# A change to a kernel

A Trainium2 kernel in raw Bass. Each change is traced through the code before it is run; then its result is given, and at the end why.

## The inputs

From the reference program:

~~~python
kernel_name = 'mk_vit_tower_cls_d1_tok_img512_r4_df463e'
~~~

The reference program's inputs, by name, type and shape:

~~~text
x: float32 [16, 1, 128, 128]
cls_tok: float32 [1, 1, 128]
L0_tok_W1_w: float32 [128, 256]
L0_tok_W1_b: float32 [128]
L0_tok_W1_sw: float32 [128, 256]
L0_tok_W1_sb: float32 [128]
L0_tok_W2_w: float32 [128, 256]
L0_tok_W2_b: float32 [128]
L0_tok_W2_sw: float32 [128, 256]
L0_tok_W2_sb: float32 [128]
L0_tok_W3_w: float32 [128, 128]
L0_tok_W3_b: float32 [128]
L0_tok_eps_in1: float32 [256]
L0_tok_eps_out1: float32 [128]
L0_tok_eps_in2: float32 [256]
L0_tok_eps_out2: float32 [128]
L0_attn_w_qkv: float32 [128, 384]
L0_attn_w_out: float32 [128, 128]
L0_attn_b_out: float32 [128]
L0_attn_norm_g: float32 [1, 8, 1, 1]
L0_attn_norm_b: float32 [1, 8, 1, 1]
L0_ffn_router_w: float32 [128, 8]
L0_ffn_w1: float32 [8, 128, 512]
L0_ffn_b1: float32 [8, 512]
L0_ffn_w2: float32 [8, 512, 128]
L0_ffn_b2: float32 [8, 128]
L0_ffn_gamma: float32 [8, 128]
L0_ffn_beta: float32 [8, 128]
~~~

## The kernel

This version passes the check below. Parts that the changes do not touch are left out, as marked.

~~~python
import math
from contextlib import ExitStack
import numpy as np
import concourse.bass as bass
from concourse import mybir
F32 = mybir.dt.float32
I32 = mybir.dt.int32
U32 = mybir.dt.uint32
ALU = mybir.AluOpType
ACT = mybir.ActivationFunctionType
AX = mybir.AxisListType
P = 128
IMAGES, SIDE, PATCH = 16, 128, 16
GRID = SIDE // PATCH
PATCHES = GRID * GRID
TOKENS = IMAGES * PATCHES
FEATURES = PATCH * PATCH
HALVES = FEATURES // P
TILES = TOKENS // P
CLS = TILES // 2
NT = TILES + 1
BANK = 512
CHUNKS = TOKENS // BANK
CT = TILES // CHUNKS
HEADS, HD = 8, 16
HP = HEADS // 2
KEYS = PATCHES + 1
GROUPS = 4
VW = 2 * HD + 2
GT = TILES // GROUPS
# ... lines 31 to 33 left out
CHUNK_AT = [0, CLS + 1]
ROUTED = [(0, CLS + 1), (CLS + 1, CLS + 1 + CT // 2), (CLS + 1 + CT // 2, NT)]
PARTS = len(ROUTED)
PART_AT, PART_T = [0, CLS + 1, CLS + 1 + CT // 2], [CT, CT // 2, CT // 2]
PATCH_TILE = [0, CT, CT + CT // 2]
# ... lines 39 to 47 left out
NW, AHEAD, FIRST_ROWS, ROW_SEMS = 10, 5, 8, 16
# ... lines 49 to 54 left out
def columns(spec):
    at, found = 0, {}
# ... lines 57 to 62 left out
def vit_tower(nc, patches, noise, body, b1, w1b1, w2, gb2, out):
    ctx = ExitStack()
    with ctx:
        def sb(name, shape, dtype=F32):
            return ctx.enter_context(nc.sbuf_tensor(name, shape, dtype))
        def sem(name):
            return ctx.enter_context(nc.semaphore(name))
        rows = nc.dram_tensor("rows", (EXPERTS * SEG * P, ROW), F32, kind="Internal").ap()
        back = nc.dram_tensor("back", (P * K * NT, P), F32, kind="Internal").ap()
        pack = nc.dram_tensor("pack", (P, EXPERTS, PACK), F32, kind="Internal").ap()
        xT_oT = sb("xT_oT", [P, CHUNKS * HALVES * BANK])
        xT = xT_oT[:, :].rearrange("p (c h n) -> p c h n", c=CHUNKS, h=HALVES)
# ... lines 75 to 86 left out
        D = sb("D", [P, GROUPS, HP, GI, PATCHES])
        SQ = sb("SQ", [P, GROUPS, HP, GI, PATCHES])
# ... lines 89 to 96 left out
        last_parts = sb("last_parts", [P, 4 * TOKENS])
        r_sb = last_parts[:, 0:TOKENS]
        gn_sb = last_parts[:, TOKENS:2 * TOKENS]
        gT = sb("gT", [P, TOKENS])
# ... lines 101 to 107 stand in the diff
        rstd = sb("rstd", [P, NT])
        e_base = sb("e_base", [P, NT])
        ln_eps = sb("ln_eps", [P, 2])
        xn = sb("xn", [P, NT, P])
        xsT = sb("xsT", [P, IMAGES, 2, PATCHES])
        qT = sb("qT", [P, IMAGES, PATCHES])
        kTm = sb("kTm", [P, IMAGES, 2, PATCHES])
        vb = sb("vb", [P, IMAGES, HP, VW])
# ... lines 116 to 120 left out
        after = sb("after", [P, PATCHES])
        after_raw = sb("after_raw", [P, PATCHES])
# ... lines 123 to 127 left out
        tab = sb("tab", [P, P])
        E1 = NT * EXPERTS
        mu = sb("mu", [P, GROUPS, GT * HP, 2])
        m2 = sb("m2", [P, GROUPS, GT * HP, 2])
        ss = sb("ss", [P, GROUPS, GT * HP, 2])
        sd = sb("sd", [P, GROUPS, GT * HP, 2])
        rs = sb("rs", [P, GROUPS, GT * HP, 2])
        rg = sb("rg", [P, GROUPS, GT * HP, 2])
        mg = sb("mg", [P, GROUPS, GT * HP, 2])
        cf = sb("cf", [P, GROUPS, GT * HP, 2])
        att_eps = sb("att_eps", [P, 1])
        normed = [sb(f"normed{b}", [P, GT * P]) for b in range(2)]
        shifted = [sb(f"shifted{b}", [P, GT * P]) for b in range(2)]
        mixed = [sb(f"mixed{b}", [P, GT, P]) for b in range(2)]
        oT = xT_oT[:, 0:TOKENS]
        acc = sb("acc", [P, NT, P])
        x2k = sb("x2k", [P, NT, K, ROW])
# ... lines 145 to 155 left out
        beta_sel = sb("beta_sel", [P, NT, P])
# ... lines 157 to 180 left out
        gate_k = sb("gate_k", [P, K, NT, EXPERTS])
        gate = sb("gate", [P, NT, EXPERTS])
        gateT = sb("gateT", [P, P])
        moe_eps = sb("moe_eps", [P, 1])
# ... lines 185 to 191 stand in the diff
        GROUP_AT = [CHUNK_AT[g // 2] + GT * (g % 2) for g in range(GROUPS)]
        LN2_TILES = [(CLS, CLS + 1)] + [(a, a + GT) for a in GROUP_AT]
        D_flat = D[:, :, :, :, :].rearrange("p g h i k -> p (g h i k)")
        packed = [(D_flat, last_parts)[b % 2][:, b // 2 * PACK:(b // 2 + 1) * PACK] for b in range(NW)]
# ... lines 196 to 209 left out
        ps = ctx.enter_context(nc.psum_tensor("ps", [P, 8, BANK], F32))
# ... lines 211 to 213 left out
        def bd(name, rows=P):
            a, b = BODY_AT[name]
            return body_sb[0:rows, a:b]
# ... lines 217 to 219 left out
        ident = bd("ident")
        factors_in, noise_in, body_in, patches_in = sem("factors_in"), [sem("noise_in0"), sem("noise_in1")], sem("body_in"), [sem("patches_in0"), sem("patches_in1")]
        back_blank = sem("back_blank")
        w2_loaded, blank_set, rows_blank = sem("w2_loaded"), sem("blank_set"), sem("rows_blank")
        f_parts, f_done, w_done, b_done = sem("f_parts"), sem("f_done"), sem("w_done"), sem("b_done")
        f_abs_done = sem("f_abs_done")
        consts_set, pow_const = sem("consts_set"), sem("pow_const")
        gate_ps, inner_ps = sem("gate_ps"), sem("inner_ps")
# ... lines 228 to 234 stand in the diff
        q_done, k_done, v_done, cls_done = sem("q_done"), sem("k_done"), sem("v_done"), sem("cls_done")
        neg_set, vb_zero, pick_zero, after_iota, after_set, tab_set = (
            sem("neg_set"), sem("vb_zero"), sem("pick_zero"), sem("after_iota"), sem("after_set"), sem("tab_set"))
        head_set, head_row = sem("head_set"), sem("head_row")
        scores_ps, D_done, squared, o_ps, sums_ps, vsum_ps = (
            sem("scores_ps"), sem("D_done"), sem("squared"), sem("o_ps"), sem("sums_ps"), sem("vsum_ps"))
        head_steps, ss_done, sd_done, mixed_done, oT_ps, oT_done = (
            sem("head_steps"), sem("ss_done"), sem("sd_done"), sem("mixed_done"), sem("oT_ps"), sem("oT_done"))
        proj_ps, acc_done = sem("proj_ps"), sem("acc_done")
# ... lines 244 to 248 left out
        dlt_done, exp_gate, den_done, gate_set = sem("dlt_done"), sem("exp_gate"), sem("den_done"), sem("gate_set")
# ... lines 250 to 252 left out
        gate_k_done, gates_done = sem("gate_k_done"), sem("gates_done")
        gateT_ps, gateT_done, beta_sel_done, beta_ps, base_done = (
            sem("gateT_ps"), sem("gateT_done"), sem("beta_sel_done"), sem("beta_ps"), sem("base_done"))
# ... lines 256 to 270 left out
        def store_stripe(queue, n, b):
            queue.dma_start(out[4 * n + b:4 * (n + 1):2, 1:KEYS, :].rearrange("t r d -> r t d"),
                            acc[PATCHES * b:PATCHES * (b + 1), PIECE_AT[n]:PIECE_AT[n] + 2, :]).then_inc(stored, 16)
# ... lines 274 to 287 left out
        def _(sp):
# ... lines 289 to 292 left out
            sp.dma_start(body_sb[:, :], body).then_inc(body_in, 16)
# ... lines 294 to 299 left out
            sp.dma_start(back.rearrange("(p k t) d -> p k t d", k=K, t=NT)[:, :, CLS, :], blank[:, 0:K, 0:P]).then_inc(back_blank, 16)
            sp.dma_start(pack[:, :, 0:HIDDEN + FT], w1b1).then_inc(packed_up, 16)
            sp.dma_start(pack[:, :, HIDDEN + FT:PACK],
                         gb2.rearrange("e g d -> e (g d)").unsqueeze(0).to_broadcast([P, EXPERTS, 2 * P])).then_inc(packed_up, 16)
# ... lines 304 to 307 left out
            sp.wait_ge(gate_set, 1)
            sp.wait_ge(x2_twice, 1)
            for k in range(K):
                row_k = sp.value_load(row_at[0:1, k, CLS:CLS + 1], min_val=0, max_val=EXPERTS * SEG * P - 1)
                sp.dma_start(rows[bass.ds(row_k, 1), :], x2k[0:1, CLS, k, :]).then_inc(cls_dispatched, 16)
# ... lines 313 to 329 left out
            for n in range(len(PIECES)):
                sp.wait_ge(both_added, n + 1)
                store_stripe(sp, n, 0)
                if n == 1:
                    sp.dma_start(out[:, 0:1, :].rearrange("t r d -> r t d"),
                                 acc[0:1, CLS:CLS + 1, :].to_broadcast([1, IMAGES, P])).then_inc(stored, 16)
            sp.wait_ge(stored, 16 * (2 * len(PIECES) + 1))
        @block.gpsimd
        def _(pool):
            nc.gpsimd.memset(e_base[:, :], math.e).then_inc(pow_const, 1)
            nc.gpsimd.iota(after_raw[:, :], [[1, PATCHES]], 0, -1, allow_small_or_imprecise_dtypes=True).then_inc(after_iota, 1)
            nc.gpsimd.iota(n_raw[:, :], [[0, 1]], 2, 1, allow_small_or_imprecise_dtypes=True).then_inc(after_iota, 1)
            nc.gpsimd.memset(vb[:, :, :, :], 0.0).then_inc(vb_zero, 1)
# ... lines 343 to 350 left out
            for c in range(PARTS):
                nc.gpsimd.memset(keep[c][:, :, :], 1.0).then_inc(upto_set, 1)
            pool.wait_ge(upto_set, 2 + PARTS)
            nc.gpsimd.tensor_scalar(upto[:, :], upto[:, :], 0.0, -1.0, ALU.is_gt, ALU.add).then_inc(tables_set, 1)
            for c in range(PARTS):
                nc.gpsimd.memset(keep[c][:, :, 0:1], 0.0).then_inc(tables_set, 1)
# ... lines 357 to 372 stand in the diff
                nc.gpsimd.tensor_tensor(ex[:, a:b], e_base[:, a:b], dlt[:, a:b], ALU.pow).then_inc(exp_gate, 1)
            def dispatch(t, c):
                pool.wait_ge(row_at_done, c + 1)
                pool.wait_ge(gate_set, c + 1)
                pool.wait_ge(x2_twice, c + 1)
                for k in range(K):
                    nc.gpsimd.indirect_dma_start(
                        rows, bass.IndirectOffsetOnAxis(ap=row_at[:, k, t:t + 1], axis=0), x2k[:, t, k, :], None,
                        bounds_check=EXPERTS * SEG * P - 1, oob_is_err=False).then_inc(dispatched, 16)
# ... lines 382 to 384 left out
            dispatch(0, 0)
            dispatch(1, 0)
            dispatch(2, 0)
# ... lines 388 to 395 stand in the diff
            def with_bias(j):
                pool.wait_ge(xg_loaded[j % ROW_SEMS], 16 * (j // ROW_SEMS + 1))
                pool.wait_ge(pack_loaded[j % NW], 16 * (j // NW + 1))
                if j >= 3:
                    pool.wait_ge(y_done, j - 2)
                nc.gpsimd.tensor_tensor(xgb[j % 3][:, :], xg[j][:, 0:P], packed[j % NW][:, HIDDEN + FT + P:PACK],
                                        ALU.add).then_inc(xgb_done, 1)
# ... lines 403 to 414 left out
        def _(act):
# ... lines 416 to 445 left out
            nc.scalar.activation(neg_cls[:, :], ps[:, 7, 0:1], ACT.Copy, scale=-1.0).then_inc(neg_set, 1)
            act.wait_ge(cls_ps, 1)
            nc.scalar.activation(v_cls_b[:, :], ps[:, 7, 2:3], ACT.Copy, scale=bd("b_col")).then_inc(cls_done, 1)
# ... lines 449 to 451 left out
            nc.scalar.activation(v_rep[:, :], ones[:, :], ACT.Copy, scale=v_cls_b[:, 0:1]).then_inc(cls_done, 1)
# ... lines 453 to 458 left out
            def copy_q(c):
                act.wait_ge(q_ps, c + 1)
                act.wait_ge(cls_done, 2)
                nc.scalar.activation(qT[:, 8 * c:8 * (c + 1), :], ps[:, Q_BANK[c], :].rearrange("p (i r) -> p i r", r=PATCHES),
                                     ACT.Identity, bias=q_cls[:, 0:1]).then_inc(q_done, 1)
            def copy_k(c):
                act.wait_ge(k_ps, c + 1)
                for a in range(2):
                    nc.scalar.activation(kTm[:, 8 * c:8 * (c + 1), a, :],
                                         ps[:, K_BANK[c], :].rearrange("p (i r) -> p i r", r=PATCHES), ACT.Copy,
                                         scale=bd("par_scaled")[:, a:a + 1]).then_inc(k_done, 1)
            def copy_v(g):
                act.wait_ge(v_ps, g + 1)
                act.wait_ge(after_set, 8)
                for a in range(2):
                    rows64 = slice(PATCHES * a, PATCHES * (a + 1))
                    nc.scalar.copy(
                        vb[rows64, g * GI:(g + 1) * GI, :, HD * a:HD * (a + 1)].rearrange("p i h d -> p (i h) d"),
                        ps[rows64, V_BANK[g], :].rearrange("p (n e d) -> p n e d", e=2, d=HD)[:, :, a, :]).then_inc(v_done, 1)
# ... lines 478 to 480 left out
            def root(g):
                act.wait_ge(ss_done, g + 1)
                act.wait_ge(zeros_set, 5)
                nc.scalar.activation(sd[:, g, :, :], ss[:, g, :, :], ACT.Sqrt, scale=bd("inv_n"), bias=att_eps[:, 0:1]
                                     ).then_inc(sd_done, 1)
            def copy_oT(g):
                act.wait_ge(oT_ps, g + 1)
                nc.scalar.copy(oT[:, g * GT * P:(g + 1) * GT * P], ps[:, 4 + g % 2, GT * P:2 * GT * P]).then_inc(oT_done, 1)
            def copy_norm2(c):
                a = PATCH_TILE[c] * P
                act.wait_ge(x2T_ps, c + 2)
                nc.scalar.copy(x2T[:, a:a + PART_T[c] * P], ps[:, X2_BANK[c], 0:PART_T[c] * P]).then_inc(x2T_done, 1)
# ... lines 493 to 497 left out
            copy_q(0)
            copy_k(0)
            copy_v(0)
            square(0)
            copy_v(1)
            norm2_deviation(0)
            norm_deviation(2)
            square(1)
# ... lines 506 to 517 stand in the diff
            nc.scalar.copy(x2T_cls[:, :], ps[:, LG_BANK[0], BANK - 1:BANK]).then_inc(x2T_cls_done, 1)
            copy_norm2(0)
            square(2)
            square(3)
            twice(0)
            root(2)
            copy_oT(2)
# ... lines 525 to 535 stand in the diff
            first_tiles = [act.value_load(tile_of[0:1, j:j + 1], min_val=0, max_val=EXPERTS * SEG - 1) for j in range(FIRST_ROWS)]
            for j in range(FIRST_ROWS):
                load_rows(act, j, first_tiles[j])
            def units(j):
# ... lines 540 to 549 left out
            def scaled(j):
                act.wait_ge(u_done, j + 1)
                nc.scalar.activation(z[j], u[j % 2][:, :], ACT.Copy, scale=yg[j % 2][:, 0:1]).then_inc(z_done, 1)
# ... lines 553 to 565 left out
        def _(dve):
# ... lines 567 to 577 left out
            nc.vector.tensor_tensor(f_noise[:, :], f_root[:, :], f_sign[:, :], ALU.mult).then_inc(f_done, 1)
# ... lines 579 to 590 left out
            nc.vector.tensor_tensor(b_noisy[:, :], nz("sb"), fz("eo_col"), ALU.mult).then_inc(f_done, 1)
            dve.wait_ge(f_done, 4)
            nc.vector.tensor_tensor(b_noisy[:, :], b_noisy[:, :], nz("b"), ALU.add).then_inc(b_done, 1)
# ... lines 594 to 596 left out
            for half in range(2):
# ... lines 598 to 602 left out
                nc.vector.memset(vb[rows64, :, :, 2 * HD + half:2 * HD + half + 1], 1.0).then_inc(after_set, 1)
                nc.vector.memset(pick[rows64, half:half + 1], 1.0).then_inc(after_set, 1)
            nc.vector.memset(h[:, CLS, :], 0.0).then_inc(consts_set, 1)
            nc.vector.memset(acc[:, CLS, :], 0.0).then_inc(consts_set, 1)
            def stats(src, sem_done, n, tiles=LN_TILES):
# ... lines 608 to 611 left out
                for t in range(a, b):
                    last = nc.vector.bn_aggr(mv[:, t, :], st[:, t, :])
                last.then_inc(sem_done[1], 1)
            def normalise(dst, src, sd_sem, rstd_sem, out_sem, n, tiles=LN_TILES):
# ... lines 616 to 619 left out
                for t in range(a, b):
                    nc.vector.tensor_scalar(dst[:, t, :], src[:, t, :], mv[:, t, 0:1], rstd[:, t:t + 1],
                                            ALU.subtract, ALU.mult).then_inc(out_sem, 1)
            Q = BANK // 4
            def recip_of(c):
# ... lines 625 to 640 left out
                nc.vector.scalar_tensor_tensor(out=r[:, 2 * Q:4 * Q], in0=n[:, 0:2 * Q], scalar=2.0, in1=inv_pair[:, :],
                                               op0=ALU.add, op1=ALU.mult).then_inc(recip_steps, 1)
                dve.wait_ge(recip_steps, 7 * c + 7)
            def mish_start(c):
# ... lines 645 to 649 left out
                nc.vector.scalar_tensor_tensor(out=n_sb[:, sl], in0=e_sb[:, sl], scalar=2.0, in1=e_sb[:, sl],
                                               op0=ALU.add, op1=ALU.mult).then_inc(mish_dve, 1)
                dve.wait_ge(mish_dve, 3 * c + 2)
                nc.vector.tensor_scalar(m_sb[:, last_half], n_sb[:, last_half], 2.0, None, ALU.add).then_inc(mish_dve, 1)
                dve.wait_ge(mish_dve, 3 * c + 3)
            def mish_end(c):
                sl = slice(c * BANK, (c + 1) * BANK)
                dve.wait_ge(gate_read, c + 1)
                nc.vector.tensor_tensor(gn_sb[:, sl], g_sb[:, sl], n_sb[:, sl], ALU.mult).then_inc(gn_done, 1)
                dve.wait_ge(gn_done, c + 1)
                nc.vector.tensor_tensor(gn_sb[:, sl], gn_sb[:, sl], r_sb[:, sl], ALU.mult).then_inc(gT_done, 1)
                dve.wait_ge(gT_done, 2 * c + 1)
                dve.wait_ge(inner_ps, c + 1)
                nc.vector.scalar_tensor_tensor(out=gT[:, sl], in0=ps[:, 2 * c + 1, :], scalar=b_noisy[:, 1:2],
                                               in1=gn_sb[:, sl], op0=ALU.add, op1=ALU.mult).then_inc(gT_done, 1)
            def embed(c):
                dve.wait_ge(h_ps, c + 1)
                nc.vector.tensor_tensor(h[:, CHUNK_AT[c]:CHUNK_AT[c] + CT, :],
                                        ps[:, 4 + c, :].rearrange("p (t d) -> p t d", d=P),
                                        posb[:, :].unsqueeze(1).to_broadcast([P, CT, P]), ALU.add).then_inc(h_done, 1)
                dve.wait_ge(h_done, c + 1)
                stats(h, (bn1_done, ln_stats), c + 1)
            def evict(g):
                dve.wait_ge(scores_ps, g + 1)
                dve.wait_ge(after_set, 8)
                nc.vector.tensor_tensor(
                    D[:, g, :, :, :], ps[:, 0:HP, 0:GI * PATCHES].rearrange("p h (i k) -> p h i k", k=PATCHES),
                    after[:, :].unsqueeze(1).unsqueeze(1).to_broadcast([P, HP, GI, PATCHES]), ALU.mult).then_inc(D_done, 1)
            def head_sums(g):
# ... lines 679 to 681 left out
                nc.vector.tensor_scalar(mu[:, g, :, :], sums, bd("inv_n"), None, ALU.mult).then_inc(head_steps, 1)
                dve.wait_ge(head_steps, 8 * g + 1)
                nc.vector.tensor_tensor(m2[:, g, :, :], mu[:, g, :, :], sums, ALU.mult).then_inc(head_steps, 1)
                dve.wait_ge(head_steps, 8 * g + 2)
                nc.vector.tensor_tensor(ss[:, g, :, :], squares, m2[:, g, :, :], ALU.subtract).then_inc(ss_done, 1)
            def mix(g):
                b = g % 2
                per_head = [gb_row[:, s, :].rearrange("p (h a) -> p h a", a=2).unsqueeze(1).to_broadcast([P, GT, HP, 2]) for s in range(2)]
                def tiles_of_heads(x):
                    return x[:, g, :, :].rearrange("p (t h) a -> p t h a", h=HP)
                dve.wait_ge(sd_done, g + 1)
                nc.vector.reciprocal(rs[:, g, :, :], sd[:, g, :, :]).then_inc(head_steps, 1)
                dve.wait_ge(head_steps, 8 * g + 3)
                nc.vector.tensor_tensor(tiles_of_heads(rg), tiles_of_heads(rs), per_head[0], ALU.mult).then_inc(head_steps, 1)
                dve.wait_ge(head_steps, 8 * g + 4)
                nc.vector.tensor_tensor(mg[:, g, :, :], mu[:, g, :, :], rg[:, g, :, :], ALU.mult).then_inc(head_steps, 1)
                nc.vector.tensor_tensor(
                    normed[b][:, :].rearrange("p (n a d) -> p n a d", a=2, d=HD),
                    ps[:, 4 + b, 0:GT * HP * VW].rearrange("p (n c) -> p n c", c=VW)[:, :, 0:2 * HD].rearrange(
                        "p n (a d) -> p n a d", d=HD),
                    rg[:, g, :, :].unsqueeze(3).to_broadcast([P, GT * HP, 2, HD]), ALU.mult).then_inc(head_steps, 1)
                dve.wait_ge(head_steps, 8 * g + 5)
                nc.vector.tensor_tensor(tiles_of_heads(cf), per_head[1], tiles_of_heads(mg), ALU.subtract).then_inc(head_steps, 1)
                dve.wait_ge(head_steps, 8 * g + 7)
                dve.wait_ge(vsum_ps, g + 1)
                nc.vector.tensor_tensor(
                    shifted[b][:, :].rearrange("p (n d) -> p n d", d=HD), ps[:, 6 + b, 0:GT * P].rearrange("p (n d) -> p n d", d=HD),
                    cf[:, g, :, :].rearrange("p n a -> p (n a)").unsqueeze(2).to_broadcast([P, GT * HEADS, HD]), ALU.mult
                ).then_inc(head_steps, 1)
                dve.wait_ge(head_steps, 8 * g + 8)
                if g >= 2:
                    dve.wait_ge(oT_ps, g - 1)
                nc.vector.tensor_tensor(mixed[b][:, :, :], normed[b][:, :].rearrange("p (t d) -> p t d", d=P),
                                        shifted[b][:, :].rearrange("p (t d) -> p t d", d=P), ALU.add).then_inc(mixed_done, 1)
            mish_start(0)
            recip_of(0)
            mish_end(0)
# ... lines 719 to 725 stand in the diff
                                        ).then_inc(head_set, 1)
            nc.vector.tensor_tensor(posb[:, :], bd("pos"), bd("b3"), ALU.add).then_inc(consts_set, 1)
            dve.wait_ge(consts_set, 5)
            stats(h, (bn1_done, ln_stats), 0)
            embed(0)
            normalise(xn, h, ln_sd, ln_rstd, xn_done, 0)
            normalise(xn, h, ln_sd, ln_rstd, xn_done, 1)
            mish_start(1)
# ... lines 734 to 740 stand in the diff
            nc.vector.tensor_copy(gb_row[:, :, :], ps[:, 7, 2 * P:2 * P + 2 * HEADS].rearrange("p (s h) -> p s h", s=2)
                                  ).then_inc(head_row, 1)
            dve.wait_ge(acc_done, 1)
            evict(0)
            stats(acc, (bn2_done, ln2_stats), 0)
            embed(1)
# ... lines 747 to 756 stand in the diff
                normalise(x2, acc, ln2_sd, ln2_rstd, x2_done, g + 1, LN2_TILES)
            def choose(c):
                a, b = ROUTED[c]
                n = b - a
                dve.wait_ge(logits_ps, c + 1)
                dve.wait_ge(tables_set, TABLES)
                lo, hi = PART_AT[c], PART_AT[c] + PART_T[c]
                nc.vector.tensor_copy(lg[:, lo:hi, :], ps[:, LG_BANK[c], lo * EXPERTS:hi * EXPERTS].rearrange("p (t e) -> p t e", e=EXPERTS)
                                      ).then_inc(lg_done, 1)
                if c == 0:
                    nc.vector.tensor_copy(lg[:, CLS, :], slot[:, 0:EXPERTS]).then_inc(lg_done, 1)
                    dve.wait_ge(lg_done, 2)
                    nc.vector.tensor_copy(lg[0:1, CLS, :], ps[0:1, LG_BANK[c], CLS * EXPERTS:(CLS + 1) * EXPERTS]).then_inc(lg_done, 1)
                dve.wait_ge(lg_done, 3 + c)
                for t in range(a, b):
                    nc.vector.max(top[:, t, :], lg[:, t, :]).then_inc(topped, 1)
                dve.wait_ge(topped, b)
                nc.vector.tensor_tensor(dlt[:, a:b], top[:, a:b, 1], top[:, a:b, 0], ALU.subtract).then_inc(dlt_done, 1)
                for t in range(a, b):
                    nc.vector.max_index(top_at[:, t, :], top[:, t, :], lg[:, t, :]).then_inc(top_index, 1)
                dve.wait_ge(top_index, b)
                nc.vector.tensor_copy(top_atf[:, a:b, :], top_at[:, a:b, 0:K]).then_inc(top_cast, 1)
            def rank_tables(c):
# ... lines 780 to 782 left out
                for k in range(K):
                    nc.vector.tensor_tensor(hot[:, k, a:b, :], iota[:, a:b, :],
                                            top_atf[:, a:b, k:k + 1].to_broadcast([P, n, EXPERTS]), ALU.is_equal
                                            ).then_inc(hot_done, 1)
                dve.wait_ge(hot_done, [2, 5, 7][c])
                if c == 0:
                    nc.vector.tensor_scalar(hot[:, :, CLS, :], hot[:, :, CLS, :], ident[:, 0:1], None, ALU.mult).then_inc(hot_done, 1)
# ... lines 790 to 796 left out
            def gates(c):
                a, b = ROUTED[c]
                dve.wait_ge(exp_gate, c + 1)
                nc.vector.tensor_scalar(den[:, a:b], ex[:, a:b], 1.0, None, ALU.add).then_inc(den_done, 1)
                dve.wait_ge(den_done, 2 * c + 1)
                nc.vector.reciprocal(x2k[:, a:b, 0, P + 1], den[:, a:b]).then_inc(den_done, 1)
                dve.wait_ge(den_done, 2 * c + 2)
                nc.vector.tensor_tensor(x2k[:, a:b, 1, P + 1], ex[:, a:b], x2k[:, a:b, 0, P + 1], ALU.mult).then_inc(gate_set, 1)
            def places(c):
# ... lines 806 to 808 left out
                nc.vector.tensor_tensor(place[:, a:b, :], ps[:, RANK_BANK[c], 0:EXPERTS * n].rearrange("p (e t) -> p t e", t=n),
                                        seg_at[:, :].unsqueeze(1).to_broadcast([P, n, EXPERTS]), ALU.add).then_inc(place_done, 1)
# ... lines 811 to 815 left out
                nc.vector.tensor_reduce(place_k[:, :, a:b], hot_place[:, :, a:b, :], AX.X, ALU.add).then_inc(place_k_done, 1)
                dve.wait_ge(place_k_done, 2 * c + 2)
                nc.vector.tensor_scalar(row_at[:, :, a:b], place_k[:, :, a:b], float(NOWHERE), None, ALU.add).then_inc(row_at_done, 1)
            def slot_tiles():
                def step(n):
                    dve.wait_ge(count_steps, n)
                dve.wait_ge(place_ps, PARTS + 1)
                nc.vector.tensor_tensor(over[:, :, :], ps[:, COUNT_BANK, 0:EXPERTS].unsqueeze(2).to_broadcast([P, EXPERTS, NT]),
                                        thr[:, :].unsqueeze(1).to_broadcast([P, EXPERTS, NT]), ALU.is_gt).then_inc(count_steps, 1)
                step(1)
                nc.vector.tensor_reduce(tiles_of[:, :], over[:, :, :], AX.X, ALU.add).then_inc(count_steps, 1)
                step(2)
                nc.vector.tensor_tensor_scan(tiles_upto[:, :], ones[:, 0:EXPERTS], tiles_of[:, :], 0.0, ALU.mult, ALU.add
                                             ).then_inc(count_steps, 1)
                nc.vector.tensor_scalar(spare[:, :], tiles_of[:, :], -1.0, float(SEG), ALU.mult, ALU.add).then_inc(count_steps, 1)
                step(4)
                nc.vector.tensor_tensor(past[:, :, :], slot[:, :].unsqueeze(2).to_broadcast([P, SLOTS, EXPERTS - 1]),
                                        tiles_upto[:, 0:EXPERTS - 1].unsqueeze(1).to_broadcast([P, SLOTS, EXPERTS - 1]), ALU.is_ge
                                        ).then_inc(count_steps, 1)
                step(5)
                nc.vector.tensor_reduce(expert_f[:, :], past[:, :, :], AX.X, ALU.add).then_inc(count_steps, 1)
                nc.vector.tensor_tensor(skipped[:, :, :], past[:, :, :],
                                        spare[:, 0:EXPERTS - 1].unsqueeze(1).to_broadcast([P, SLOTS, EXPERTS - 1]), ALU.mult
                                        ).then_inc(count_steps, 1)
                step(7)
                nc.vector.tensor_copy(expert_of[:, 0:SLOTS], expert_f[:, :]).then_inc(slots_done, 1)
                nc.vector.tensor_reduce(tile_f[:, :], skipped[:, :, :], AX.X, ALU.add).then_inc(count_steps, 1)
                step(8)
                nc.vector.tensor_tensor(tile_f[:, :], tile_f[:, :], slot[:, :], ALU.add).then_inc(count_steps, 1)
                step(9)
                nc.vector.tensor_scalar(tile_of[:, 0:SLOTS], tile_f[:, :], float(EXPERTS * SEG - 1), None, ALU.min).then_inc(slots_done, 1)
            evict(1)
            normalise(x2, acc, ln2_sd, ln2_rstd, x2_done, 0)
            normalise(xn, h, ln_sd, ln_rstd, xn_done, 2)
            head_sums(0)
            mix(0)
            head_sums(1)
            mix(1)
            residual_sums(0)
            normalise_group(0)
            residual_sums(1)
            normalise_group(1)
            evict(2)
            evict(3)
# ... lines 860 to 883 stand in the diff
            dve.wait_ge(gate_k_done, 2)
            nc.vector.tensor_tensor(gate[:, :, :], gate_k[:, 0, :, :], gate_k[:, 1, :, :], ALU.add).then_inc(gates_done, 1)
            dve.wait_ge(beta_ps, 1)
            for c in range(CHUNKS):
                at = CHUNK_AT[c]
                nc.vector.tensor_tensor(acc[:, at:at + CT, :], acc[:, at:at + CT, :],
                                        ps[:, [1, 2][c], :].rearrange("p (t d) -> p t d", d=P), ALU.add).then_inc(base_done, 1)
            nc.vector.tensor_tensor(acc[0:1, CLS, :], acc[0:1, CLS, :], ps[0:1, 5, 0:P], ALU.add).then_inc(base_done, 1)
# ... lines 892 to 894 left out
            def statistics(j):
                dve.wait_ge(y_ps, j + 1)
                dve.wait_ge(xgb_done, j + 1)
                nc.vector.tensor_tensor(y[j % 2][:, :], ps[:, 6 + j % 2, 0:P], xgb[j % 3][:, :], ALU.add).then_inc(y_done, 1)
# ... lines 899 to 902 left out
            def weighted(j):
# ... lines 904 to 906 left out
                nc.vector.scalar_tensor_tensor(out=u[j % 2][:, :], in0=y[j % 2][:, :], scalar=ymv[j % 2][:, 0:1],
                                               in1=packed[j % NW][:, HIDDEN + FT:HIDDEN + FT + P], op0=ALU.subtract, op1=ALU.mult
# ... lines 909 to 913 left out
                nc.vector.tensor_tensor(yg[j % 2][:, :], yrs[j % 2][:, :], xg[j][:, P + 1:P + 2], ALU.mult).then_inc(u_done, 1)
# ... lines 915 to 923 left out
            for n, (a, b) in enumerate(PIECES):
                dve.wait_ge(back_in[n], 16)
                nc.vector.tensor_tensor(acc[:, a:b, :], acc[:, a:b, :], back_sb[:, 0, a:b, :], ALU.add).then_inc(first_added, 1)
                dve.wait_ge(first_added, n + 1)
                nc.vector.tensor_tensor(acc[:, a:b, :], acc[:, a:b, :], back_sb[:, 1, a:b, :], ALU.add).then_inc(both_added, 1)
        @block.tensor
        def _(pe):
            mm = nc.tensor.matmul
            def project(c, k, done):
                for half in range(HALVES):
                    last = mm(ps[:, 2 * c + k, :], w_noisy[:, 2 * k + half, :], xT[:, c, half, :],
                              start=(half == 0), stop=(half == HALVES - 1))
                last.then_inc(done, 1)
# ... lines 937 to 947 left out
            def keep_warm(n, bank):
                for _ in range(n):
                    mm(ps[:, bank, 0:P], zeros[:, :], zeros[:, :], start=True, stop=True)
            def class_token():
                pe.wait_ge(body_in, 16)
                pe.wait_ge(xn_done, 1)
                nc.tensor.transpose(ps[:, 7, 0:1], xn[0:1, CLS, :], ident[0:1, 0:1]).then_inc(xnT_ps, 1)
# ... lines 955 to 957 left out
                mm(ps[:, 7, 2:3], bd("wv"), xnT_cls[:, :], start=True, stop=True).then_inc(cls_ps, 1)
# ... lines 959 to 965 left out
            def embed(c):
                pe.wait_ge(body_in, 16)
                pe.wait_ge(gT_done, 2 * (c + 1))
                for t in range(CT * c, CT * (c + 1)):
                    last = mm(ps[:, 4 + c, (t % CT) * P:(t % CT + 1) * P], gT[:, t * P:(t + 1) * P], bd("w3T"),
                              start=True, stop=True)
                last.then_inc(h_ps, 1)
            def cls_column():
                pe.wait_ge(x2_done, 1)
                pe.wait_ge(acc_done, 3)
                nc.tensor.transpose(ps[:, LG_BANK[0], BANK - 1:BANK], x2[0:1, CLS, :], ident[0:1, 0:1]).then_inc(x2T_ps, 1)
            def turn_norm(c):
                if c == 1:
                    pe.wait_ge(D_done, 2)
                for t in range(CT * c, CT * (c + 1)):
                    pe.wait_ge(xn_done, t + 2)
                    last = nc.tensor.transpose(ps[:, XN_BANK[c], (t % CT) * P:(t % CT + 1) * P], xn[:, CHUNK_AT[c] + t % CT, :], ident)
                last.then_inc(xnT_ps, 1)
            def q_and_k(c):
                pe.wait_ge(xnT_done, c + 2)
                pe.wait_ge(*[(gT_done, 2), (D_done, 2)][c])
                cols = xsT[:, 8 * c:8 * (c + 1), 0, :]
                mm(ps[:, Q_BANK[c], :], bd("wq"), cols, start=True, stop=True).then_inc(q_ps, 1)
                mm(ps[:, K_BANK[c], :], bd("wk"), cols, start=True, stop=True).then_inc(k_ps, 1)
            def values(g):
                if g == 1:
                    pe.wait_ge(tab_set, 1)
                    pe.wait_ge(head_row, 1)
                if g >= 2:
                    pe.wait_ge(D_done, 2)
                pe.wait_ge(xnT_done, g // 2 + 2)
                for i in range(GI):
                    last = mm(ps[:, V_BANK[g], i * P:(i + 1) * P],
                              xsT[:, GI * g + i, :, :].rearrange("p a r -> p (a r)"), bd("wv"), start=True, stop=True)
                last.then_inc(v_ps, 1)
            def scores(g):
# ... lines 1002 to 1009 left out
                for i in range(GI):
                    n = GI * g + i
                    for h_ in range(HP):
                        rows = slice(32 * h_, 32 * (h_ + 1))
                        last = mm(ps[:, h_, i * PATCHES:(i + 1) * PATCHES], kTm[rows, n, :, :], qT[rows, n, :],
                                  start=True, stop=True)
                last.then_inc(scores_ps, 1)
            def sum_values(g):
                pe.wait_ge(after_set, 8)
                pe.wait_ge(v_done, 2 * (g + 1))
                if g >= 2:
                    pe.wait_ge(acc_done, g)
                if g == 3:
# ... lines 1023 to 1031 stand in the diff
                if g == 3:
                    pe.wait_ge(x2T_done, 1)
                if g >= 2:
                    pe.wait_ge(oT_done, g - 1)
                for i in range(GI):
                    n = GI * g + i
                    for h_ in range(HP):
                        at = (i // 2 * HP + h_) * VW
                        last = mm(ps[PATCHES * (i % 2):PATCHES * (i % 2 + 1), 4 + g % 2, at:at + VW], D[:, g, h_, i, :], vb[:, n, h_, :],
                                  start=True, stop=True)
                last.then_inc(o_ps, 1)
            def sum_squares(g):
                pe.wait_ge(squared, g + 1)
                for i in range(GI):
                    for h_ in range(HP):
                        at = GT * HP * VW + (i // 2 * HP + h_) * 2
                        last = mm(ps[PATCHES * (i % 2):PATCHES * (i % 2 + 1), 4 + g % 2, at:at + 2], SQ[:, g, h_, i, :], pick[:, :],
                                  start=True, stop=True)
                last.then_inc(sums_ps, 1)
            def turn_mixed(g):
                pe.wait_ge(mixed_done, g + 1)
                for t in range(GT):
                    last = nc.tensor.transpose(ps[:, 4 + g % 2, (GT + t) * P:(GT + t + 1) * P], mixed[g % 2][:, t, :], ident)
                last.then_inc(oT_ps, 1)
            def output(g):
# ... lines 1057 to 1063 stand in the diff
                    pe.wait_ge(oT_done, 2)
                else:
                    pe.wait_ge(D_done, GROUPS)
                for i in range(PART_T[c]):
                    t = PART_AT[c] + i
                    pe.wait_ge(x2_done, PATCH_TILE[c] + i + 2)
                    last = nc.tensor.transpose(ps[:, X2_BANK[c], i * P:(i + 1) * P], x2[:, t, :], ident)
                last.then_inc(x2T_ps, 1)
            def route(c):
                pe.wait_ge(x2T_done, c + 1)
                pe.wait_ge(x2T_cls_done, 1)
                for i in range(PART_T[c]):
                    t = PART_AT[c] + i
                    at = (PATCH_TILE[c] + i) * P
                    last = mm(ps[:, LG_BANK[c], t * EXPERTS:(t + 1) * EXPERTS], x2T[:, at:at + P], bd("router"), start=True, stop=True)
                if c == 0:
                    last = mm(ps[0:1, LG_BANK[c], CLS * EXPERTS:(CLS + 1) * EXPERTS], x2T_cls[:, :], bd("router"), start=True, stop=True)
                last.then_inc(logits_ps, 1)
            def rank(c):
# ... lines 1083 to 1088 left out
                for p in range(c):
                    pe.wait_ge(upto_done, p + 1)
                    mm(to, ones[:, :], upto_tile[p][:, :, ROUTED[p][1] - ROUTED[p][0] - 1:ROUTED[p][1] - ROUTED[p][0]].to_broadcast([P, EXPERTS, n]),
                       start=(p == 0), stop=False)
                pe.wait_ge(chosen_done, c + 1)
                mm(to, upto[:, :], chosen[c][:, :, :].rearrange("p e t -> p (e t)"), start=(c == 0), stop=False)
                pe.wait_ge(upto_done, c + 1)
                mm(to, ones[:, :], upto_tile[c][:, :, :].rearrange("p e t -> p (e t)"), start=False, stop=True).then_inc(place_ps, 1)
            keep_warm(KEEP_WARM[0], 6)
            embed(0)
            keep_warm(KEEP_WARM[1], 6)
# ... lines 1100 to 1102 left out
            q_and_k(0)
            values(0)
            scores(0)
            embed(1)
            values(1)
            scores(1)
            weigh(0)
            sum_values(0)
            sum_squares(0)
            weigh(1)
# ... lines 1113 to 1125 stand in the diff
            turn_norm2(0)
            scores(3)
            route(0)
            weigh(2)
# ... lines 1130 to 1144 left out
            for c in range(PARTS):
                last = mm(ps[:, COUNT_BANK, 0:EXPERTS], ones[:, :], upto_tile[c][:, :, ROUTED[c][1] - ROUTED[c][0] - 1],
                          start=(c == 0), stop=(c == PARTS - 1))
            last.then_inc(place_ps, 1)
            pe.wait_ge(gates_done, 1)
            nc.tensor.transpose(ps[0:E1, GATE_BANK, 0:P], gate[:, :, :].rearrange("p t e -> p (t e)"), ident).then_inc(gateT_ps, 1)
            pe.wait_ge(gateT_done, 1)
            pe.wait_ge(beta_sel_done, 1)
            for c in range(CHUNKS):
                mm(ps[:, [1, 2][c], :], gateT[0:E1, :], beta_sel[0:E1, CHUNK_AT[c]:CHUNK_AT[c] + CT, :].rearrange("p t d -> p (t d)"),
                   start=True, stop=True)
            mm(ps[0:1, 5, 0:P], gateT[0:E1, 0:1], beta_sel[0:E1, CLS, :], start=True, stop=True).then_inc(beta_ps, 1)
            def turn_slots(j):
# ... lines 1158 to 1160 left out
                nc.tensor.transpose(ps[:, j % 2, 0:P], xg[j][:, 0:P], ident).then_inc(xgT_ps, 1)
            def first_product(j):
# ... lines 1163 to 1166 left out
                for f in range(FT):
                    last = mm(ps[:, 2 + 2 * (j % 2) + f // 2, f % 2 * P:(f % 2 + 1) * P], packed[j % NW][:, f * P:(f + 1) * P],
                              xgT[j % 2][:, :], start=True, stop=True)
                    if f % 2 == 1:
                        last.then_inc(hid_ps, 1)
            def second_product(j):
# ... lines 1173 to 1175 left out
                for f in range(FT):
                    pe.wait_ge(hid_done, FT * j + f + 1)
                    last = mm(ps[:, 6 + j % 2, 0:P], hid[j % 2][:, f, :],
                              w2_all[:, bass.ds(expert_j, 1), f, :].rearrange("p a n -> p (a n)"),
                              start=(f == 0), stop=(f == FT - 1))
                last.then_inc(y_ps, 1)
# ... lines 1182 to 1194 left out
def constants():
# ... lines 1196 to 1202 left out
    sel = (np.arange(P)[:, None] // EXPERTS) == np.arange(TILES + 1)[None, :]
    f = np.float32
    return {"sel": sel.astype(f), "eye": np.tile(np.eye(EXPERTS, dtype=f).reshape(1, -1), (P, 1)), "pos": np.tile(pe, (2, 1)), "ident": np.eye(P, dtype=f), "mask": mask.astype(f),
# ... lines 1206 to 1214 left out
def kernel(**inputs):
# ... lines 1216 to 1233 left out
        return np.repeat(vec.reshape(HP, 2).T, PATCHES, axis=0)
    body = pack(BODY_COLS, dict(
# ... lines 1236 to 1238 left out
        beta_rep=np.tile(a["L0_ffn_beta"], (TILES + 1, 1)), gamma_rows=np.tile(a["L0_ffn_gamma"], (TILES + 1, 1)),
# ... lines 1240 to 1258 left out
~~~

## The check

Each version is built for the chip and then run in the instruction-level simulator with its race detector on. The run must end, and the outputs must be finite and agree with the reference within bounds. A version can fail by a data race, a semaphore race, a deadlock, NaN or inf, wrong values, a read of memory that it has not written, or a refusal by the build. The simulator fills memory that was never written with NaN and refuses most reads of bytes that still belong to an earlier tile.

## Change 1, to the kernel above

~~~diff
--- before.py
+++ after.py
@@ -101,7 +101,7 @@
         table_scrap = sb("table_scrap", [P, 4])
         zeros = sb("zeros", [P, P])
         h = sb("h", [P, NT, P])
-        hb = sb("hb", [P, NT, P])
+        hb_cls = sb("hb_cls", [P, P])
         st = sb("st", [P, NT, 6])
         mv = sb("mv", [P, NT, 2])
         ln_dev = sb("ln_dev", [P, NT])
@@ -185,7 +185,7 @@
         w2_all = sb("w2_all", [P, EXPERTS, FT, P])
         V_BANK = [6, 7, 2, 3]
         Q_BANK, K_BANK, XN_BANK = [0, 0], [1, 1], [6, 3]
-        WARM, KEEP_WARM, REWARM = 16, [11, 7, 6, 4, 3], 10
+        WARM, KEEP_WARM, REWARM = 16, [11, 10, 4, 0, 0], 10
         TABLES = 6 + PARTS
         X2_BANK, LG_BANK, RANK_BANK, COUNT_BANK, GATE_BANK = [5, 0, 4], [7, 1, 5], [2, 3, 6], 0, 7
         LN_TILES = [(CLS, CLS + 1), (0, CT), (CLS + 1, NT)]
@@ -228,7 +228,7 @@
         gate_read, exp_done, mish_dve, gn_done, gT_done = (
             sem("gate_read"), sem("exp_done"), sem("mish_dve"), sem("gn_done"), sem("gT_done"))
         recip_steps = sem("recip_steps")
-        h_ps, h_done, hb_done = sem("h_ps"), sem("h_done"), sem("hb_done")
+        h_ps, h_done = sem("h_ps"), sem("h_done")
         ln_stats, ln_sd, ln_rstd = sem("ln_stats"), sem("ln_sd"), sem("ln_rstd")
         xn_done, xnT_ps, xnT_done = sem("xn_done"), sem("xnT_ps"), sem("xnT_done")
         q_ps, k_ps, v_ps, cls_ps = sem("q_ps"), sem("k_ps"), sem("v_ps"), sem("cls_ps")
@@ -357,16 +357,6 @@
             pool.wait_ge(blank_set, 1)
             nc.gpsimd.memset(blank[:, :, P:P + 1].bitcast(U32), SKIP).then_inc(blank_set, 1)
             pool.wait_ge(pow_const, 1)
-            pool.wait_ge(tab_set, 1)
-            pool.wait_ge(h_done, 2)
-            pool.wait_ge(xn_done, NT)
-            for c in range(CHUNKS):
-                at = CHUNK_AT[c]
-                nc.gpsimd.tensor_tensor(hb[:, at:at + CT, :], h[:, at:at + CT, :],
-                                        tab[:, :].unsqueeze(1).to_broadcast([P, CT, P]), ALU.add).then_inc(hb_done, 1)
-            nc.gpsimd.tensor_tensor(beta_sel[0:E1, :, :], bd("beta_rep", E1).unsqueeze(1).to_broadcast([E1, NT, P]),
-                                    bd("sel", E1).unsqueeze(2).to_broadcast([E1, NT, P]), ALU.mult
-                                    ).then_inc(beta_sel_done, 1)
             def exp_gates(c):
                 a, b = ROUTED[c]
                 pool.wait_ge(dlt_done, c + 1)
@@ -388,8 +378,8 @@
             dispatch(3, 0)
             exp_gates(1)
             dispatch(CLS + 1, 1)
+            dispatch(CLS + 2, 1)
             exp_gates(2)
-            dispatch(CLS + 2, 1)
             dispatch(CLS + 3, 2)
             dispatch(CLS + 4, 2)
             pool.wait_ge(back_blank, 16)
@@ -506,12 +496,12 @@
             root(0)
             copy_norm(1)
             root(1)
+            copy_q(1)
             copy_oT(0)
-            copy_q(1)
             copy_k(1)
+            copy_v(2)
             copy_oT(1)
             norm2_deviation(1)
-            copy_v(2)
             copy_v(3)
             norm2_deviation(2)
             act.wait_ge(x2T_ps, 1)
@@ -525,11 +515,15 @@
             root(3)
             copy_oT(3)
             norm2_deviation(3)
+            copy_norm2(1)
             norm2_deviation(4)
-            copy_norm2(1)
             twice(1)
             copy_norm2(2)
             twice(2)
+            act.wait_ge(body_in, 16)
+            for t in range(NT):
+                last = nc.scalar.activation(beta_sel[0:E1, t, :], bd("beta_rep", E1), ACT.Copy, scale=bd("sel", E1)[:, t:t + 1])
+            last.then_inc(beta_sel_done, 1)
             act.wait_ge(gateT_ps, 1)
             nc.scalar.copy(gateT[0:E1, :], ps[0:E1, GATE_BANK, 0:P]).then_inc(gateT_done, 1)
             act.wait_ge(slots_done, 2)
@@ -719,7 +713,7 @@
             dve.wait_ge(body_in, 16)
             dve.wait_ge(consts_set, 2)
             nc.vector.tensor_copy(h[0:1, CLS, :], bd("cls", 1)).then_inc(consts_set, 1)
-            nc.vector.tensor_tensor(hb[0:1, CLS, :], bd("cls", 1), bd("bout", 1), ALU.add).then_inc(consts_set, 1)
+            nc.vector.tensor_tensor(hb_cls[0:1, :], bd("cls", 1), bd("bout", 1), ALU.add).then_inc(consts_set, 1)
             heads = body_sb[:, BODY_AT["g_tab"][0]:BODY_AT["b_tab"][1]].rearrange("p (s h) -> p s h", s=2)
             for a in range(2):
                 nc.vector.tensor_scalar(gb_tmp[:, :, :, a], heads, ident[:, PATCHES * a:PATCHES * a + 1], None, ALU.mult
@@ -734,7 +728,7 @@
             recip_of(1)
             mish_end(1)
             dve.wait_ge(proj_ps, 1)
-            nc.vector.tensor_tensor(acc[0:1, CLS, :], ps[0:1, 7, P:2 * P], hb[0:1, CLS, :], ALU.add).then_inc(acc_done, 1)
+            nc.vector.tensor_tensor(acc[0:1, CLS, :], ps[0:1, 7, P:2 * P], hb_cls[0:1, :], ALU.add).then_inc(acc_done, 1)
             dve.wait_ge(after_set, 8)
             nc.vector.scalar_tensor_tensor(out=tab[:, :], in0=ps[:, 7, P:2 * P], scalar=n_col[:, 0:1], in1=bd("bout"),
                                            op0=ALU.mult, op1=ALU.add).then_inc(tab_set, 1)
@@ -747,10 +741,9 @@
             dve.wait_ge(head_row, 1)
             def residual_sums(g):
                 at = GROUP_AT[g]
-                dve.wait_ge(hb_done, g // 2 + 1)
                 dve.wait_ge(proj_ps, g + 2)
                 nc.vector.tensor_tensor(acc[:, at:at + GT, :], ps[:, 6 + g % 2, GT * P:2 * GT * P].rearrange("p (t d) -> p t d", d=P),
-                                        hb[:, at:at + GT, :], ALU.add).then_inc(acc_done, 1)
+                                        h[:, at:at + GT, :], ALU.add).then_inc(acc_done, 1)
                 dve.wait_ge(acc_done, g + 2)
                 stats(acc, (bn2_done, ln2_stats), g + 1, LN2_TILES)
             def normalise_group(g):
@@ -860,24 +853,25 @@
             choose(0)
             rank_tables(0)
             head_sums(2)
+            mix(2)
             places(0)
             gates(0)
-            mix(2)
             head_sums(3)
             mix(3)
             residual_sums(2)
+            normalise_group(2)
             residual_sums(3)
-            normalise_group(2)
+            choose(1)
             normalise_group(3)
-            choose(1)
             rank_tables(1)
+            gates(1)
             choose(2)
             places(1)
             rank_tables(2)
-            gates(1)
             places(2)
+            slot_tiles()
             gates(2)
-            slot_tiles()
+            dve.wait_ge(gate_set, PARTS)
             for k in range(K):
                 nc.vector.tensor_tensor(gate_k[:, k, :, :], hot[:, k, :, :],
                                         x2k[:, :, k, P + 1:P + 2].to_broadcast([P, NT, EXPERTS]), ALU.mult).then_inc(gate_k_done, 1)
@@ -1023,9 +1017,11 @@
                     pe.wait_ge(lg_done, 3)
                 for i in range(GI):
                     n = GI * g + i
-                    last = mm(ps[PATCHES * (i % 2):PATCHES * (i % 2 + 1), 6 + g % 2, i // 2 * P:(i // 2 + 1) * P], after[:, :],
-                              vb[:, n, :, 0:2 * HD], start=True, stop=True)
-                last.then_inc(vsum_ps, 1)
+                    mm(ps[PATCHES * (i % 2):PATCHES * (i % 2 + 1), 6 + g % 2, i // 2 * P:(i // 2 + 1) * P], after[:, :],
+                       vb[:, n, :, 0:2 * HD], start=True, stop=True)
+                pe.wait_ge(tab_set, 1)
+                mm(ps[:, 6 + g % 2, GT * P:2 * GT * P], ident, tab[:, :].unsqueeze(1).to_broadcast([P, GT, P]),
+                   start=True, stop=False).then_inc(vsum_ps, 1)
             def weigh(g):
                 pe.wait_ge(D_done, g + 1)
                 pe.wait_ge(v_done, 2 * (g + 1))
@@ -1057,7 +1053,7 @@
                 pe.wait_ge(oT_done, g + 1)
                 for t in range(GT):
                     last = mm(ps[:, 6 + g % 2, (GT + t) * P:(GT + t + 1) * P], oT[:, (g * GT + t) * P:(g * GT + t + 1) * P], bd("wout"),
-                              start=True, stop=True)
+                              start=False, stop=(t == GT - 1))
                 last.then_inc(proj_ps, 1)
             def turn_norm2(c):
                 if c == 0:
@@ -1113,13 +1109,14 @@
             turn_norm(1)
             sum_squares(1)
             sum_values(1)
+            q_and_k(1)
             turn_mixed(0)
-            q_and_k(1)
+            values(2)
             output(0)
+            values(3)
             turn_mixed(1)
-            values(2)
             output(1)
-            values(3)
+            keep_warm(KEEP_WARM[2], 4)
             scores(2)
             sum_values(2)
             cls_column()
~~~

### Trace

1. Diff by hunk.
   - `hb` [P,NT,P] becomes `hb_cls` [P,P].
   - `KEEP_WARM` values change.
   - `hb_done` is dropped.
   - Pool loses the `hb` adds, the `beta_sel` product, and waits on `tab_set`, `h_done` 2 and `xn_done` NT.
   - Pool issues `dispatch(CLS + 2, 1)` before `exp_gates(2)`.
   - ACT moves `copy_q(1)`, `copy_v(2)` and `copy_norm2(1)` earlier, and gains nine `beta_sel` activations.
   - The DVE class row uses `hb_cls`. `residual_sums` adds `h`.
   - The DVE tail is reordered: `mix(2)`, `normalise_group(2)`, `choose(1)`, `gates(1)`, `slot_tiles`, plus a `gate_set` wait.
   - `sum_values` adds an identity product of `tab` into bank 6/7, columns 256:512. `output` accumulates onto it.
   - PE reorders `q_and_k(1)`, `values(2)` and `values(3)`, and adds `keep_warm` into bank 4.

2. Constants: TILES=8, NT=9, CLS=4, CT=4, GROUPS=4, GT=2, GI=4 (IMAGES/GROUPS), E1=72. `GROUP_AT` = [0,2,5,7]. The `hb` tensor shrinks from 4608 to 512 bytes per partition, so space falls.

3. Is the residual still the same sum? Before, it was ps + (h + tab). Now `mm(ps[:, 6 + g % 2, GT * P:2 * GT * P], ident, tab...to_broadcast([P, GT, P]), start=True, stop=False)` puts ident.T @ tab = tab into both 128-column blocks. `output(g)` adds t=0 in 256:384 and t=1 in 384:512 with `start=False`, and DVE adds `h`. The algebra matches. A 2-D output with a 3-D moving operand already occurs in `q_and_k`; 256 fp32 columns fit one bank.

4. Do the written bits survive until `output(g)`? The Trainium skill's page on PSUM says `first_mm` clears bits across the whole bank on the written quadrants, keeps the data, and then sets the bits of its own columns. M=128 covers all four quadrants. The vsum data in columns 0:256 stays and is not accumulated on again.
   - For g=0, PE issues after `sum_values(0)`: sums into bank 4, weigh into 5, `turn_norm(1)` into 3, sums into 5, `sum_values(1)` into 7, `q_and_k(1)` into 0 and 1, `turn_mixed(0)` into 4, `values(2)` into 2, then `output(0)` into 6. No printed call touches bank 6.
   - For g=1 on bank 7: banks 0, 1, 4, 2, 6, 3 and 5 intervene, then `output(1)`. The class-column transpose to bank 7 column 511 comes after `output(1)`.
   - For g=2 on bank 6, the printed calls are `cls_column` (7), `turn_norm2(0)` (5), `scores(3)` (0-3), `route(0)` (7), `weigh(2)` (4).
   - For g=3, the calls around it on PE are left out. `pe.wait_ge(lg_done, 3)` puts the product after `route(0)` has been read.

5. Does the new product overwrite live PSUM? `sum_values(0)` waits `v_done` 2, so `values(0)` in bank 6 has been read; g=1 waits `v_done` 4. For g=2, `acc_done` 2 is the class row plus `residual_sums(0)`, the reader of bank 6 columns 256:512. For g=3, `acc_done` 3 covers group 1 in bank 7, and `lg_done` 3 implies `x2T_cls_done` through `route(0)`. Each reader is named by a wait.

6. Can DVE read bank 6 while PE writes it? `mix(g)` waits `vsum_ps` g+1, now on the tab product. The skill says matmuls complete in program order, so the vsum products are covered too. `output(g)` waits `oT_done` g+1, which follows `mixed_done` and hence the last read by `mix(g)`. `residual_sums(g)` waits `proj_ps` g+2. The read of columns 0:256 while a group is open in 256:512 is a synchronised read, which the skill allows.

7. Is `tab` ready, and can its wait block? DVE writes it once, with `tab_set`, before `evict(0)`, from the class projection. `sum_values(0)` waits for `D_done`-fed copies of values anyway, and `tab_set` depends on nothing after it. No cycle.

8. `keep_warm(KEEP_WARM[2], 4)` writes bank 4, columns 0:128, after `output(1)`. `copy_oT(0)` read bank 4 before `oT_done` 1, which `output(0)` waited on; `mix(0)` finished earlier still. Bank 5 is separate. Zero counts elsewhere make the loop empty.

9. `h` in `residual_sums`: `embed(c)` ends with `dve.wait_ge(h_done, c + 1)` on DVE before stats, and both embeds precede. `hb_cls` has its increment on `consts_set`; the total remains 5 (two memsets, `h` row, `hb_cls`, `posb`) and DVE waits for 5 before the class row. Shapes [1,128] agree.

10. `beta_sel` on ACT: partitions 0:72, input `bd("beta_rep", E1)`, scale a [72,1] column of `sel`. A per-partition scale with Copy is the documented affine, and `scale=bd("b_col")` is the same form. `body_in` 16 is waited. Only the ninth activation increments; the skill states that ScalarE is strict FIFO, so PE's `beta_sel_done` 1 follows all nine. No other printed writer of `beta_sel` remains.

11. Removed Pool waits: were `h_done` 2 or `xn_done` ordering later Pool work? `exp_gates` waits `dlt_done` and `dispatch` waits `row_at_done`, `gate_set` and `x2_twice`. The next printed Pool write is `xgb`, with its own waits.

12. Middle order, ACT against PE. `copy_q(1)` needs `q_ps` 2, and PE issues `q_and_k(1)` before `turn_mixed(0)`. `copy_v(2)` needs `v_ps` 3, from `values(2)` before `output(0)`. `copy_oT(1)` needs `turn_mixed(1)`, which follows `output(0)`, which needs only `oT_done` 1. `values(3)` into bank 3 waits `xnT_done` 3, after `copy_norm(1)` read it. Semaphore orders for q, k and v are unchanged. No loop.

13. Tail order on DVE. `mix(2)` before `places(0)` needs `vsum_ps` 3 and `sd_done` 3; neither shows a dependence on `places(0)`. `head_steps` still runs 2 then 6 per group in order. `normalise_group(2)` needs `norm2_deviation(3)`, fed by `residual_sums(2)`; ACT reaches it after `copy_oT(3)`, and `mix(3)` has run.

14. Does `choose(1)` before `normalise_group(3)` deadlock? It needs `logits_ps` 2, so `x2T_done` 2, so `turn_norm2(1)`, whose last wait is `x2_done` 4+1+2=7. The count after group 2 is 1+2+2+2=7. ACT runs `copy_norm2(1)` before `norm2_deviation(4)`. A cycle exists only if PE places `turn_norm2(2)` before `route(1)`; those PE lines are left out, so this stays open without evidence for a fault.

15. Gates and dispatch. `gates(1)` waits `exp_gate` 2, issued before Pool's dispatches. `dispatch(CLS + 1, 1)` and `dispatch(CLS + 2, 1)` need `row_at_done` 2 from `places(1)`, before which DVE needs only `choose(2)`; that asks nothing of Pool. Then Pool runs `exp_gates(2)`, and DVE's `gates(2)` follows `slot_tiles`. `dve.wait_ge(gate_set, PARTS)` orders the gate reads that now directly follow the last gate write.

16. Weighing. No printed line gives a fault. The riskiest new access is the `start=False` product in `output(g)`; the bits set by the tab product and the absence of other printed writes to that bank close it. The open point is the unseen PE order around `route(1)`, where a hang would be the failure. A pass is the forecast.

Verdict before the run: it passes the check (chance of passing: 82 in 100).

### Result

The version passed the check. It also gave the right result on a Trainium2 chip.

## Why change 1 passed

A near version failed with a data race:

~~~text
RaceCondition: Single-core race (core 0)
READ(x2k) without proper synchronization with prior op WRITE(x2k) which is DVE instruction #246, but this READ is only synchronized with DVE instructions through #245.
Prior Instruction I-2014 : DVE TensorTensor wait:S[den_done]>=6 out=[dt.float32@x2k_set+2079:[[2340, 128], [260, 2]]] in=[dt.float32@ex_set+7:[[9, 128], [1, 2]], dt.float32@x2k_set+1949:[[2340, 128], [260, 2]]] op=AluOpType.mult  update:S[gate_set]++1
[cut]
~~~

From that version to this one:

~~~diff
--- before.py
+++ after.py
@@ -872,4 +872,5 @@
             slot_tiles()
             gates(2)
+            dve.wait_ge(gate_set, PARTS)
             for k in range(K):
                 nc.vector.tensor_tensor(gate_k[:, k, :, :], hot[:, k, :, :],
@@ -1116,5 +1117,5 @@
             turn_mixed(1)
             output(1)
-            keep_warm(KEEP_WARM[2], 0)
+            keep_warm(KEEP_WARM[2], 4)
             scores(2)
             sum_values(2)
~~~

The change breaks most easily at the end of the DVE list. The kernel before ran `gates(2)` and then `slot_tiles()`. DVE instructions issued after the last gate write were followed by waits up to `step(9)`, which covered that write before the `gate_k` products. With `slot_tiles()` moved ahead of `gates(2)`, those waits no longer lie between. `dve.wait_ge(gate_set, PARTS)` replaces them: `gates` increments `gate_set` once per part, 3 in all.

The near version lacks that line. Its message names the write waiting `den_done` >= 6 = 2*2+2, so `gates(2)`. Offset 2079 = 7*260+259 is tile 7, k=1, column `P + 1`. The reader is likely the k=1 product, since the k=0 column comes from the reciprocal that `den_done` 6 covers, which fits "through #245".

The deciding rule: a same-engine read-after-write on DVE needs a wait or an explicit drain; the message reports the read as without proper synchronization, and the VectorE page says that the DRAIN after every DVE op does not make such a read safe. That page also measured that one intervening DVE op removes the stale read, and the k=0 product intervenes. The near version's harm on a chip is therefore unclear, and no chip run of it is shown. The `keep_warm` bank also differs, but the message concerns only `x2k`.

The trace in hindsight. The forecast was right. Step 15 decided it, by tying the `gate_set` wait to reads that directly follow the last gate write; step 16 ranked another access as riskiest.

Step 7, "waits for `D_done`-fed copies of values", is false: `sum_values(0)` waits `after_set` and `v_done`, and `copy_v` waits `v_ps` and `after_set`. It is `weigh(0)`, issued before it on PE, that waits `D_done` 1, and `evict(0)` follows the `tab` write on DVE, so the conclusion holds.

Step 8, "Zero counts elsewhere make the loop empty": only indices 3 and 4 are 0; `KEEP_WARM[0]` is 11 and `[1]` is 10, both printed with bank 6.

Step 15, "asks nothing of Pool": `choose(2)` waits `tables_set` 9, which Pool increments; `choose(0)` had already waited for the same count. In the same step, "issued before Pool's dispatches" is too wide: `exp_gates(1)` follows the four dispatches of part 0 and precedes only those of parts 1 and 2.

Step 14 rested on left-out PE lines around `route(1)`; the pass settles that doubt, a hang. Step 4 left PE calls near group 3 unseen, and its right values are settled too. Step 10 took completion order from a FIFO queue; the simulator accepted it and the chip result was right.

To carry over. When a block of DVE work with its own waits is moved from between a DVE write and a later DVE read, check that another wait that covers the write, or an explicit drain, stands before the read.
